# A change to a kernel

A Trainium2 kernel in raw Bass. Each change is traced through the code before it is run; then its result is given, and at the end why.

## The inputs

From the reference program:

~~~python
kernel_name = 'mk_hybrid_d1_jaxref_r8_1a0f43'
~~~

The reference program's inputs, by name, type and shape:

~~~text
L0_attn_a_x: float32 [2, 1024, 256]
L0_attn_a_Wq: float32 [256, 256]
L0_attn_a_Wk: float32 [256, 256]
L0_attn_a_Wv: float32 [256, 256]
L0_attn_a_Wo: float32 [256, 256]
L0_attn_b_attn_norm_w: float32 [256]
L0_attn_b_Wq: float32 [256, 256]
L0_attn_b_Wk: float32 [256, 256]
L0_attn_b_Wv: float32 [256, 256]
L0_attn_b_conv_q: float32 [256, 4]
L0_attn_b_conv_k: float32 [256, 4]
L0_attn_b_conv_v: float32 [256, 4]
L0_attn_b_Wbeta: float32 [32, 256]
L0_attn_b_out_norm_w: float32 [256]
L0_attn_b_Wout: float32 [256, 256]
L0_attn_b_mlp_norm_w: float32 [256]
L0_attn_b_Wgate: float32 [704, 256]
L0_attn_b_Wup: float32 [704, 256]
L0_attn_b_Wdown: float32 [256, 704]
L0_ffn_w_up_q: int32 [1024, 256]
L0_ffn_w_up_scale: float32 [1024, 4]
L0_ffn_b_up: float32 [1024]
L0_ffn_w_up_lora_a: float32 [256, 16]
L0_ffn_w_up_lora_b: float32 [16, 1024]
L0_ffn_w_down_q: int32 [256, 1024]
L0_ffn_w_down_scale: float32 [256, 16]
L0_ffn_b_down: float32 [256]
L0_ffn_w_down_lora_a: float32 [1024, 16]
L0_ffn_w_down_lora_b: float32 [16, 256]
~~~

## The kernel

This version passes the check below. Parts that the changes do not touch are left out, as marked.

~~~python
import concourse.bass as bass
from concourse import mybir
from contextlib import ExitStack
F32 = mybir.dt.float32
BF16 = mybir.dt.bfloat16
I32 = mybir.dt.int32
ACT = mybir.ActivationFunctionType
ALU = mybir.AluOpType
AX = mybir.AxisListType
B, T, D = 2, 1024, 256
H, DK = 32, 8
W = 128
NB = T // W
BT = B * W
KT = D // 128
HH = D // 128
HPH = H // HH
FF = 1024
FT = FF // 128
RANK = 16
QBLK = 64
INTER = 704
IT = (INTER + 127) // 128
TAPS = 4
C = 4
NC_ = W // C
VH = 2
VR = DK // VH
PAIRS_K = [(i, j) for i in range(1, C) for j in range(i)]
PAIRS_Q = [(i, j) for i in range(C) for j in range(i + 1)]
NPK, NPQ = len(PAIRS_K), len(PAIRS_Q)
PIECE_PAIRS = [(0, 0), (0, 1), (1, 0), (1, 1), (0, 2), (2, 0)]
SROWS = DK * len(PIECE_PAIRS)
MROW = SROWS
PADROW = SROWS + 3
BIG = 1e30
LOG_EXP_SET = "natural_log_exp_and_others"
LN_EPS, RMS_EPS, L2_MIN2 = 1e-5, 1e-6, 1e-24
HALF = FT // 2
# ... lines 40 to 46 stand in the diff
def layer_program(nc, a):
    with ExitStack() as ctx:
        def sb(name, shape, dt=F32):
            return ctx.enter_context(nc.sbuf_tensor(name, shape, dt))
        def sem(name):
            return ctx.enter_context(nc.semaphore(name))
        q_pieces = nc.dram_tensor("q_pieces", (NB, 3, HH, 128, B, W), BF16, kind="Internal").ap()
        k_pieces = nc.dram_tensor("k_pieces", (3, HH, 128, B, W + T), BF16, kind="Internal").ap()
        lane_q = nc.dram_tensor("lane_q", (B, HH, 128, W), F32, kind="Internal").ap()
        lane_k = nc.dram_tensor("lane_k", (B, HH, 128, W), F32, kind="Internal").ap()
        lane_v = nc.dram_tensor("lane_v", (B, HH, 128, W), F32, kind="Internal").ap()
        lane_o = nc.dram_tensor("lane_o", (B, HH, 128, W), F32, kind="Internal").ap()
        ident = sb("ident", [128, 128])
        ones = sb("ones", [128, 128])
# ... lines 61 to 75 left out
        wdown_b = sb("wdown_b", [128, IT, D])
        norm_w = sb("norm_w", [128, 3, KT])
        conv_w = sb("conv_w", [128, 3, HH, TAPS])
        w_up = sb("w_up", [128, KT, FF])
        w_dn = sb("w_dn", [128, FT, D])
        b_up = sb("b_up", [128, FT])
# ... lines 82 to 85 left out
        tok_c = sb("tok_c", [128, B, D])
# ... lines 87 to 94 left out
        stats_c = sb("stats_c", [128, B, 6])
        mv_c = sb("mv_c", [128, B, 2])
        lnv_c = sb("lnv_c", [128, B])
        rstd_c = sb("rstd_c", [128, B])
        rs_o = sb("rs_o", [128, BT])
# ... lines 100 to 103 left out
        z_c = sb("z_c", [128, B, D])
        hid = sb("hid", [128, FT, BT])
        hid_c = sb("hid_c", [128, HALF, BT])
        sqk = sb("sqk", [128, 2, HH * BT])
        conv = sb("conv", [128, 3, HH * BT])
# ... lines 109 to 121 left out
        o_rows = tok_c[:].rearrange("p b d -> p (b d)")
        rden = sb("rden", [128, HPH])
        raw = sb("raw", [128, 3, HH, B, TAPS - 1 + W])
# ... lines 125 to 129 left out
        tm = sb("tm", [128, NC_, C, C])
        mm_ = sb("mm_", [128, C, C, NC_])
        tmp_t = sb("tmp_t", [128, NC_, C])
        k_til = sb("k_til", [128, NC_, C, DK])
        tmp_k = prodk.rearrange("p h b q c -> p (h b q c)")[:, 0:NC_ * C * DK].rearrange("p (c i k) -> p c i k", i=C, k=DK)
        lane_buf = sb("lane_buf", [128, NC_ * VR * C * (DK + 1)])
        first = lane_buf[:].rearrange("p (c v i k) -> p c v i k", v=VR, i=C, k=DK + 1)
        tmp_v = sb("tmp_v", [128, NC_, VR, C])
        u_l = sb("u_l", [128, NC_, VR, C])
        pair_l = u_l[:].rearrange("p c v i -> p (c v i)").rearrange("p (a c) -> p a c", c=NC_)
        state = sb("state", [128, NC_ + 1, VR, DK, C + 1])
# ... lines 141 to 145 left out
        bank = [ctx.enter_context(nc.psum_tensor(f"bank{i}", [128, 512], F32)) for i in range(8)]
# ... lines 147 to 198 left out
        x1_ready = sem("x1_ready")
# ... lines 200 to 205 left out
        projb_done = sem("projb_done")
        raw_ready = sem("raw_ready")
# ... lines 208 to 235 left out
        var_c_ready = sem("var_c_ready")
        rstd_c_ready = sem("rstd_c_ready")
        tok_c_ready = sem("tok_c_ready")
# ... lines 239 to 253 left out
        inner = [(i, min(128, INTER - 128 * i)) for i in range(IT)]
# ... lines 255 to 276 left out
        s_dn = lane_buf[:, KT * FF:KT * FF + FT * D]
# ... lines 278 to 294 left out
        def _(sp):
# ... lines 296 to 299 left out
            sp.dma_start(q_dn.rearrange("p (k n) -> p k n", k=FT),
                         a["q_dn"].rearrange("(k p) n -> p k n", p=128)).then_inc(quant_in, 16)
            for half in range(128 // QBLK):
# ... lines 303 to 307 left out
                for k in range(FT):
# ... lines 309 to 340 left out
            def pieces_to_dram(n):
                sp.wait_ge(piece3, n * 2 + 2)
                for p in range(3):
# ... lines 344 to 346 left out
                    for hh in range(HH):
                        sp.dma_start(k_pieces[p, hh, :, :, bass.ds(n * W + W, W)],
                                     pieces[:, 1, p, hh * BT:(hh + 1) * BT].rearrange("p (b t) -> p b t", b=B)
# ... lines 350 to 365 left out
            def to_lanes_dma(n, after_c):
                sp.wait_ge(unit_ready, n * 2 + 2)
                sp.wait_ge(silu_ready, n * 3 + 3)
                for s, dst in enumerate((lane_q, lane_k, lane_v)):
                    for hh in range(HH):
                        sp.dma_start(dst[:, hh].rearrange("b p t -> p b t"),
                                     conv[:, s, hh * BT:(hh + 1) * BT].rearrange("p (b t) -> p b t", b=B)
# ... lines 373 to 382 left out
            def body(t, scan=True, following=True, front=True):
                n = t + 1
                if front:
                    load_x(t + 2, scan)
                if following:
                    for g in range(2):
                        load_max(n, g)
                    for g in range(2, NG):
                        sp.wait_ge(scores2, n * N_UNITS + (g - 1) * UPG)
# ... lines 392 to 397 left out
                if scan:
                    outputs_out(t)
                    outputs_in(t, front)
                if front:
                    if not scan:
                        sp.wait_ge(pieces_out, (t + 2) * 144 + 144)
                    for g in range(2):
                        sp.wait_ge(scores2, n * N_UNITS + (g + 3) * UPG)
                        load_stacks(t + 2, g)
                    load_residual(t + 2)
                if following:
                    to_lanes_dma(n, scan)
                if scan:
                    sp.wait_ge(out_ready, t + 1)
                    sp.dma_start(out_v[bass.ds(t, 1)].rearrange("n p b d -> (n p) b d"), z_c[:]
# ... lines 413 to 419 left out
            body(-1, scan=False)
# ... lines 421 to 426 left out
        def _(pool):
# ... lines 428 to 431 left out
            pool.memset(raw[:], 0.0).then_inc(zeroed, 1)
# ... lines 433 to 443 left out
            def first_terms(n):
                pool.wait_ge(scanned, n + 1)
                terms_of(pool, slice(0, NC_ // 2)).then_inc(terms_ready, 1)
            def ffn_bias(n):
                pool.wait_ge(x1_ready, n + 1)
# ... lines 449 to 452 left out
            def residual(n):
                pool.wait_ge(y_ready, n + 1)
                pool.tensor_tensor(x2_c[:], x2_c[:], z_c[:], ALU.add).then_inc(xy_ready, 1)
            def ffn_bias_c(n):
                pool.wait_ge(tok_c_ready, n * 2 + 2)
                for b in range(B):
                    last = pool.tensor_tensor(z_c[:, b], z_c[:, b], b_dn[:], ALU.add)
                last.then_inc(x3b_ready, 1)
            def til(n):
# ... lines 462 to 464 left out
                for j in range(C):
                    for i in range(j, C):
                        dst = first[:, :, :, i, DK] if j == 0 else tmp_v[:, :, :, i]
                        last = pool.tensor_tensor(dst, tm[:, :, i, j:j + 1].broadcast_to([128, NC_, VR]),
# ... lines 469 to 475 left out
            def body(t, scan=True, following=True):
                nonlocal steps
                steps = 0
                if scan:
# ... lines 480 to 482 left out
                if scan:
# ... lines 484 to 488 left out
            body(-1, scan=False)
# ... lines 490 to 494 left out
        def _(act):
# ... lines 496 to 511 left out
            def turn_next(n):
                act.wait_ge(turned_next, n + 1)
                act.copy(feat[:].rearrange("p k b t -> p (k b t)"), bank[7][:]).then_inc(feat_next, 1)
# ... lines 515 to 517 left out
            def turn_a(n, k):
                act.wait_ge(turned, n * 3 + k)
                act.copy(feat[:].rearrange("p k b t -> p (k b t)"), bank[0][:]).then_inc(feat_ready, 1)
            def turn_c(n, k):
                act.wait_ge(turned_c, n * 2 + k)
                act.copy(feat_c[:].rearrange("p k b t -> p (k b t)"), bank[7][:]).then_inc(feat_c_ready, 1)
            def hold(n):
                act.wait_ge(z_ready, n + 1)
                act.wait_ge(out_stored, n * 16 + 16)
                act.copy(z_c[:], z[:])
                act.copy(x2_c[:], x2[:]).then_inc(held, 1)
            def piece_first(n, after_p):
                for s in range(2):
# ... lines 531 to 534 left out
                    act.copy(pieces[:, s, 0], bank[6 + s][:]).then_inc(piece1, 1)
            def piece_second(n):
                for s in range(2):
                    act.wait_ge(rest1, n * 2 + s + 1)
                    act.copy(pieces[:, s, 1], rest[:, s]).then_inc(piece2, 1)
            def values_keep(n):
                act.wait_ge(qkv_done, n * 3 + 3)
                act.copy(v_next[:].rearrange("p b d -> p (b d)"), bank[2][:]).then_inc(v_kept, 1)
            def values_out(n):
                act.wait_ge(v_kept, n + 1)
                for b in range(B):
                    last = act.copy(v_ext[:, b, 1, :, 0:DK], v_next[:, b].rearrange("p (h d) -> p h d", d=DK))
                last.then_inc(v_done, 1)
            def max_rows(n, g):
                act.wait_ge(m_turned, n * NG + g + 1)
                act.copy(m_rows[:, g % 2], bank_b[0:3 * HPH, 0:W]).then_inc(m_copied, 1)
            def exp_of(n, g, v):
                u = g * UPG + v
# ... lines 553 to 555 left out
            def out_rows(n, g):
# ... lines 557 to 559 left out
                act.copy(o_rows, bank[5][:]).then_inc(o_copied, 1)
            def attention(n, after_c, front):
                for pair in range(NG // 2):
                    g = 2 * pair
                    if pair and front:
                        piece_second(n + 1)
                    max_rows(n, g)
                    for v in range(UPG):
                        exp_of(n, g, v)
                        if v == TURN_AT:
                            max_rows(n, g + 1)
                        if v == TURN_AT and pair == 0 and front:
                            norm_next(n + 1)
                    out_rows(n, g)
                    for v in range(UPG):
                        exp_of(n, g + 1, v)
                    out_rows(n, g + 1)
                    if pair == 0 and front:
                        turn_next(n + 1)
                        piece_first(n + 1, after_c)
                        values_keep(n + 1)
                done(act.copy(v_ext[:, :, 0, :, 0:DK], v_ext[:, :, 1, :, 0:DK]))
# ... lines 582 to 591 stand in the diff
            def norms_z(n):
                norm_a(n, 2)
                act.wait_ge(z_ready, n + 1)
                for b in range(B):
                    done(act.activation(sq[:], z[:, b], ACT.Square, accum_out=lnv[:, b:b + 1]))
                rsqrt(rstd[:], lnv[:], lnt[:], 1, 1.0 / D).then_inc(sq_rstd, 1)
# ... lines 598 to 610 stand in the diff
                act.activation(conv[:, s], conv[:, s], ACT.Silu).then_inc(silu_ready, 1)
                if s < 2:
                    act.wait_ge(silu_ready, n * 3 + s + 1)
                    act.activation(sqk[:, s], conv[:, s], ACT.Square).then_inc(sq_ready, 1)
            def l2_norms(n):
                for s in range(2):
                    act.wait_ge(ss_done, n * 2 + s + 1)
                    done(act.activation(sqk[:, s], bank[1 + s][:], ACT.Relu, bias=eps[:, 2:3]))
                    done(act.activation(sqk[:, s], sqk[:, s], ACT.Ln, bias=eps[:, 3:4]))
                    act.activation(sqk[:, s], sqk[:, s], ACT.Exp, scale=-0.5).then_inc(rn_ready, 1)
# ... lines 621 to 629 stand in the diff
                act.wait_ge(y_ready, n + 1)
                for b in range(B):
                    done(act.activation(sq[:], z_c[:, b], ACT.Square, accum_out=lnv_c[:, b:b + 1]))
                rsqrt(rstd_c[:], lnv_c[:], lnt_c[:], 1, 1.0 / D).then_inc(rstd_c_ready, 1)
            def gate_of(n, i):
                m = inner[i][1]
                act.wait_ge(gu_done, n * IT + i + 1)
                if i >= 2:
                    act.wait_ge(act_ready, n * IT + i - 1)
                act.activation(gate[0:m, i % 2], bank[6 + i % 2][0:m, 0:BT], ACT.Silu).then_inc(gate_ready, 1)
# ... lines 640 to 647 stand in the diff
                    act.activation(hid_c[:, i % HALF, :], bank[6 + i % 2][:, 0:BT], ACT.Relu,
                                   bias=b_up[:, i:i + 1]).then_inc(hid_c_ready, 1)
            def body(t, scan=True, following=True, front=True):
                nonlocal steps
                steps = 0
                n = t + 1
                if scan:
# ... lines 655 to 695 stand in the diff
            nc.scalar.preload_act_table_set(LOG_EXP_SET)
            norm_next(0)
            turn_next(0)
            piece_first(0, False)
            values_keep(0)
            values_out(0)
            piece_second(0)
            act.sem_clear(astep)
            body(-1, scan=False)
            with act.Fori(0, NB - 2) as t:
                body(t)
# ... lines 707 to 716 stand in the diff
            dve.tensor_copy(identb[:], ident[:])
            dve.tensor_copy(edge_mask[:], edge_mask_f[:])
            dve.tensor_copy(tri_mask[:], tri_mask_f[:]).then_inc(consts_cast, 1)
            dve.wait_ge(quant_in, 16 * (2 + 2 * (KT + FT)))
            dve.scalar_tensor_tensor(out=w_up[:].rearrange("p k n -> p (k n)"), in0=q_up, scalar=-7.5,
                                     in1=s_up, op0=ALU.add, op1=ALU.mult)
            dve.scalar_tensor_tensor(out=w_dn[:].rearrange("p k n -> p (k n)"), in0=q_dn, scalar=-7.5,
                                     in1=s_dn, op0=ALU.add, op1=ALU.mult).then_inc(vstep, 1)
            dve.wait_ge(vstep, 1)
            dve.wait_ge(lora_prod, 1)
            for k in range(KT):
                for c in range(2):
                    w = w_up[:, k, c * 512:(c + 1) * 512]
                    dve.tensor_tensor(w, w, bank[2 * k + c][:], ALU.add)
            for k in range(FT // 2):
                w = w_dn[:, 2 * k:2 * k + 2, :].rearrange("p a n -> p (a n)")
                dve.tensor_tensor(w, w, bank[4 + k][:], ALU.add).then_inc(lora_added, 1)
            dve.wait_ge(weights_in, 16 * (len(plain) + IT))
# ... lines 735 to 757 left out
            def variance(src, st, m_v, ready):
                for b in range(B):
                    last = dve.bn_stats(st[:, b], src[:, b])
                done(last)
                for b in range(B):
                    last = dve.bn_aggr(m_v[:, b], st[:, b])
                last.then_inc(ready, 1)
            def subtract_scale(src, dst, m_v, rs, rs_sem, rs_count):
                dve.wait_ge(rs_sem, rs_count)
                for b in range(B):
                    last = dve.tensor_scalar(dst[:, b], src[:, b], m_v[:, b, 0:1], rs[:, b:b + 1],
                                             ALU.subtract, ALU.mult)
                return last
            def normalise(src, dst, st, m_v, rs, ready, rs_sem, rs_count):
                variance(src, st, m_v, ready)
                return subtract_scale(src, dst, m_v, rs, rs_sem, rs_count)
            def norm_next_vars(n):
                dve.wait_ge(x_loaded, n * 16 + 16)
                variance(x_next, stats, mv, vars_next)
            def norm_next_apply(n):
                subtract_scale(x_next, tok_next, mv, rstd, rstd_next, n + 1).then_inc(tok_next_ready, 1)
# ... lines 779 to 786 left out
            def max_unit(n, u):
                g, v = divmod(u, UPG)
# ... lines 789 to 792 left out
            def max_piece(n, g, step, before):
                nm = nmx[:, g]
                if step == 0:
                    dve.wait_ge(max_done, n * N_UNITS + (g + 1) * UPG)
                    return mark(dve.tensor_scalar(nm, mx[:, g], -1.0, None, ALU.mult))
                dve.wait_ge(vstep, before)
                if step == 1:
                    return mark(dve.tensor_copy(mpieces[:, g, 0], nm))
                if step == 2:
                    return mark(dve.tensor_tensor(nm, nm, mpieces[:, g, 0], ALU.subtract))
                if step == 3:
                    return mark(dve.tensor_copy(mpieces[:, g, 1], nm))
                dve.tensor_tensor(mpieces[:, g, 2], nm, mpieces[:, g, 1], ALU.subtract).then_inc(mpieces_ready, 1)
                return None
# ... lines 807 to 815 left out
            def first_residual(n):
# ... lines 817 to 819 left out
                dve.nop().then_inc(x1_ready, 1)
                normalise(x1, tok, stats, mv, rstd, vars_ready, rstd_ready, n * 2 + 1).then_inc(tok_ready, 1)
            def second_residual(n, after_c, front):
# ... lines 823 to 830 left out
                normalise(x2, z, stats, mv, rstd, vars_ready, rstd_ready, n * 2 + 2).then_inc(z_ready, 1)
# ... lines 832 to 835 left out
            def convolve(n, s, front):
                dve.wait_ge(raw_ready, n * 3 + s + 1)
                if front and s == 0:
                    dve.wait_ge(pieces_out, n * 144 + 288)
                for tap in range(TAPS):
                    for hh in range(HH):
                        src = raw[:, s, hh, :, tap:tap + W]
                        dst = conv[:, s, hh * BT:(hh + 1) * BT].rearrange("p (b t) -> p b t", b=B)
# ... lines 844 to 849 left out
                    if tap < TAPS - 1:
                        done(last)
                last.then_inc(conv_ready, 1)
            def keep_taps():
                dve.tensor_copy(raw[:, :, :, :, 0:TAPS - 1].rearrange("p s h b t -> p (s h b) t"),
                                raw[:, :, :, :, W:W + TAPS - 1].rearrange("p s h b t -> p (s h b) t"))
# ... lines 856 to 863 left out
            def products(n):
                dve.wait_ge(unit_ready, n * 2 + 2)
                for hh in range(HH):
                    kk = conv[:, 1, hh * BT:(hh + 1) * BT].rearrange("p (b c i) -> p b i c", b=B, i=C)
                    qq = conv[:, 0, hh * BT:(hh + 1) * BT].rearrange("p (b c i) -> p b i c", b=B, i=C)
                    at = 0
                    for left, lo in ((kk, 1), (qq, 0)):
                        for i in range(lo, C):
                            m = i if lo else i + 1
                            for b in range(B):
                                last = dve.tensor_tensor(prodk[:, hh, b, at:at + m, :], kk[:, b, 0:m],
                                                         left[:, b, i:i + 1].broadcast_to([128, m, NC_]), ALU.mult)
                            at += m
                last.then_inc(prod_ready, 1)
            def inverse_head(n):
# ... lines 879 to 883 left out
                for at, (i, j) in enumerate(PAIRS_K):
                    dve.scalar_tensor_tensor(out=pair_l[:, at, :], in0=pair_l[:, at, :], scalar=-1.0,
                                             in1=bc[:, :, i], op0=ALU.mult, op1=ALU.mult)
                for at, (i, j) in enumerate(PAIRS_Q):
                    dve.tensor_copy(mm_[:, i, j, :], pair_l[:, NPK + at, :])
                done(dve.tensor_copy(state[:, 0, :, :, C], state[:, NC_, :, :, C]))
            def inverse_rows(n):
                for i in range(1, C):
                    for j in reversed(range(i)):
                        at = PAIRS_K.index((i, j))
                        g = pair_l[:, at, :].rearrange("p (c o) -> p c o", o=1).broadcast_to([128, NC_, j + 1])
# ... lines 895 to 897 left out
                        else:
                            done(dve.tensor_tensor(tmp_t[:, :, 0:j + 1], g, tm[:, :, j, 0:j + 1], ALU.mult))
                            done(dve.tensor_tensor(row, row, tmp_t[:, :, 0:j + 1], ALU.add))
                dve.nop().then_inc(tm_ready, 1)
            def til_keys(n):
                dve.wait_ge(lanes_in, n * 48 + 48)
                kc = k_l[:].rearrange("p k (c i) -> p c i k", i=C)
                for j in range(C):
                    for i in range(j, C):
                        last = dve.tensor_tensor(
                            (k_til if j == 0 else tmp_k)[:, :, i, :],
                            tm[:, :, i, j:j + 1].broadcast_to([128, NC_, DK]), kc[:, :, j, :], ALU.mult)
                    done(last)
                    if j:
                        done(dve.tensor_tensor(k_til[:, :, j:C, :], k_til[:, :, j:C, :],
                                               tmp_k[:, :, j:C, :], ALU.add))
            def between(n, at, before, front):
                if at in MAX_AT:
                    max_unit(n, MAX_AT.index(at))
                for g, start, stride in PIECES_AT:
                    if at in range(start, start + 5 * stride, stride):
                        return max_piece(n, g, (at - start) // stride, before)
                if at == OUT_AT[0]:
                    out_scale(n, 0)
                if at == OUT_AT[1]:
                    out_scale(n, 1)
                if front and at == NEXT_AT[0]:
                    norm_next_vars(n + 1)
                if front and at == NEXT_AT[1]:
                    norm_next_apply(n + 1)
                if front and at == REST_AT:
                    rests_first(n + 1)
                if front and at == REST2_AT:
                    rests_second(n + 1)
                return before
            def scan(n, lo, hi, following, front):
                kc = k_l[:].rearrange("p k (c i) -> p c k i", i=C)
                if lo == 0:
                    dve.wait_ge(til_ready, n + 1)
                other = None
                for c in range(lo, hi):
                    at = mark(dve.tensor_tensor(
# ... lines 940 to 944 left out
                    dve.wait_ge(vstep, at)
                    at = mark(dve.tensor_reduce(u_l[:, c], first[:, c], AX.X, ALU.add))
                    if following:
                        other = between(n + 1, 4 * c + 1, other, front)
                    dve.wait_ge(vstep, at)
                    at = mark(dve.tensor_tensor(
# ... lines 951 to 955 left out
                    dve.wait_ge(vstep, at)
                    at = mark(dve.tensor_reduce(state[:, c + 1, :, :, C], state[:, c], AX.X, ALU.add))
                    if following:
                        other = between(n + 1, 4 * c + 3, other, front)
                    dve.wait_ge(vstep, at)
                    if (c + 1) * (DK + 1) >= NC_ // 2 * (DK + C) > c * (DK + 1):
                        dve.nop().then_inc(scanned, 1)
                return other
            def reduce_terms(half):
                cs = slice(half * NC_ // 2, (half + 1) * NC_ // 2)
                return dve.tensor_reduce(o_l[:, :, cs], out_terms, AX.X, ALU.add)
            def behind_scan(n, has_scan, following, front, other):
                at = 4 * NC_
                def next_part(count):
                    nonlocal at, other
                    for _ in range(count):
                        if following:
                            other = between(n + 1, at, other, front)
                        at += 1
                next_part(LAST_AT + 1 - at)
                if has_scan:
                    dve.wait_ge(terms_ready, n + 1)
                    done(reduce_terms(0))
                    done(terms_of(dve, slice(NC_ // 2, NC_)))
                if following:
                    out_scale(n + 1, 2)
                if has_scan:
# ... lines 983 to 985 left out
            def output_norm(n):
                dve.wait_ge(ors_ready, n + 1)
                dve.wait_ge(oss_done, n + 1)
                for hh in range(HH):
                    last = dve.scalar_tensor_tensor(out=o_n[:, hh].rearrange("p b t -> p (b t)"),
                                                    in0=o_t[:, hh].rearrange("p b t -> p (b t)"), scalar=-1.0,
                                                    in1=rs_o[:], op0=ALU.mult, op1=ALU.mult)
                last.then_inc(on_ready, 1)
            def y_of(n):
                dve.wait_ge(wout_done, n + 1)
                dve.wait_ge(held, n + 1)
                dve.tensor_tensor(flat(z_c), bank[6][:], flat(z_c), ALU.add).then_inc(y_ready, 1)
            def y_tok(n):
                dve.wait_ge(rstd_c_ready, n * 2 + 1)
                dve.wait_ge(y_ready, n + 1)
                for b in range(B):
                    last = dve.tensor_scalar(tok_c[:, b], z_c[:, b], rstd_c[:, b:b + 1], None, ALU.mult)
                last.then_inc(tok_c_ready, 1)
            def act_of(n, i):
                m = inner[i][1]
                dve.wait_ge(gate_ready, n * IT + i + 1)
                if i == HALF:
                    dve.wait_ge(mlp_half, n + 1)
                dve.tensor_tensor(hid_c[0:m, i % HALF], bank[6 + i % 2][0:m, BT:2 * BT], gate[0:m, i % 2],
                                  ALU.mult).then_inc(act_ready, 1)
            def third_residual(n):
                dve.wait_ge(mlp_done, n + 1)
                dve.wait_ge(xy_ready, n + 1)
# ... lines 1014 to 1021 stand in the diff
                for b in range(B):
                    last = dve.tensor_tensor(z_c[:, b], bank[4 + b][:, 0:D], z_c[:, b], ALU.add)
                last.then_inc(out_ready, 1)
            def body(t, has_scan=True, following=True, front=True):
                nonlocal steps
                steps = 0
                n = t + 1
                other = scan(t, AHEAD, NC_, following, front) if has_scan else None
                if following and not has_scan:
                    for at in range(4 * NC_):
                        other = between(n, at, other, front)
                behind_scan(t, has_scan, following, front, other)
                if following:
                    dve.wait_ge(o_scaled, n * 4 + 4)
                    dve.nop().then_inc(tok_ready, 1)
                    first_residual(n)
                if has_scan:
                    output_norm(t)
                    y_of(t)
# ... lines 1041 to 1070 stand in the diff
                    til_keys(n)
                    scan(n, 0, AHEAD, False, False)
                if has_scan:
                    result(t)
                dve.sem_clear(vstep)
            norm_next_vars(0)
            norm_next_apply(0)
            rests_first(0)
            rests_second(0)
            dve.sem_clear(vstep)
            body(-1, has_scan=False)
            with dve.Fori(0, NB - 2) as t:
                body(t)
            body(NB - 2, front=False)
            body(NB - 1, following=False, front=False)
        @block.tensor
        def _(pe):
# ... lines 1088 to 1092 left out
            for k in range(FT):
# ... lines 1094 to 1096 left out
            pe.wait_ge(lora_added, FT // 2)
# ... lines 1098 to 1102 left out
            def turn(src, dst_bank):
                for k in range(KT):
                    for b in range(B):
                        at = (k * B + b) * W
                        last = pe.transpose(dst_bank[:, at:at + W], src[:, b, k * 128:(k + 1) * 128], ident[:])
                return last
            def turn_a(n, k):
                pe.wait_ge(tok_ready, n * 3 + k)
                turn(tok, bank[0]).then_inc(turned, 1)
                pe.wait_ge(feat_ready, n * 3 + k)
# ... lines 1113 to 1115 left out
            def turn_c(n, k):
                pe.wait_ge(tok_c_ready, n * 2 + k)
                turn(tok_c, bank[7]).then_inc(turned_c, 1)
# ... lines 1119 to 1124 left out
            def to_tokens_c(w, tiles, final):
                for b in range(B):
                    for k, m in tiles:
                        last = pe.matmul(bank[4 + b][:, 0:D], hid_c[0:m, k % HALF, b * W:(b + 1) * W],
                                         w[0:m, k, :], start=(k == 0), stop=(k == final))
                return last
            def queries_keys(n):
                pe.wait_ge(feat_next, n + 1)
                for s in range(2):
                    for hh in range(HH):
                        for k in range(KT):
                            last = pe.matmul(bank[6 + s][:, hh * BT:(hh + 1) * BT],
# ... lines 1137 to 1145 left out
            def scores_max(n, g, lo, hi):
                if lo == 0:
                    pe.wait_ge(stacks_in[g % 2], (n * (NG // 2) + g // 2 + 1) * 16 * STACK_DMAS)
                for v in range(lo, hi):
                    u = g * UPG + v
# ... lines 1151 to 1173 left out
            def scores(n, u):
                g, v = divmod(u, UPG)
# ... lines 1176 to 1182 left out
                for hp in range(2):
                    for kb in range(2):
                        at = (hp * 2 + kb) * W
                        last = pe.matmul(pb[:, at:at + W], k_stack[:, g % 2, 2 * v + hp, kb * W:(kb + 1) * W],
# ... lines 1187 to 1189 left out
            def values(n, u):
                g, v = divmod(u, UPG)
# ... lines 1192 to 1201 left out
                if v == UPG - 1:
                    last.then_inc(pv_done, 1)
            def turn_out(n, g):
                pe.wait_ge(o_copied, n * NG + g + 1)
                if g % 2 == 0:
                    pe.wait_ge(m_copied, n * NG + g + 2)
                else:
                    pe.wait_ge(o_scaled, n * NG + g)
                for j in range(4):
                    last = pe.transpose(bank[0][:, j * W:(j + 1) * W], o_rows[:, j * W:(j + 1) * W], ident[:])
                last.then_inc(o_turned, 1)
            def attention(n, after_c, front):
                for pair in range(NG // 2):
                    g = 2 * pair
                    if pair and front:
                        pe.wait_ge(v_kept, n + 2)
                    scores_max(n, g, 0, UPG)
                    scores_max(n, g + 1, 0, MAX_TURN_AT)
                    turn_max(n, g)
                    scores_max(n, g + 1, MAX_TURN_AT, UPG)
                    if pair == 0:
# ... lines 1223 to 1225 left out
                    u0, u1 = 2 * pair * UPG, (2 * pair + 2) * UPG
                    if pair and front:
                        pe.wait_ge(rest1, n * 2 + 4)
                    scores(n, u0)
                    scores(n, u0 + 1)
                    for u in range(u0 + 1, u1 + 1):
                        if u + 1 < u1:
                            scores(n, u + 1)
                        if u == u0 + TURN_AT:
                            turn_max(n, g + 1)
                        values(n, u - 1)
                        if u == u0 + UPG + 2:
                            turn_out(n, g)
                        if u == u0 + UPG + 5 and pair == 0 and front:
# ... lines 1240 to 1253 stand in the diff
                        last = pe.matmul(bank[1 + i % 2][:, 0:BT], w_up[:, k, i * 128:(i + 1) * 128],
                                         f[:, k], start=(k == 0), stop=(k == KT - 1))
                    last.then_inc(hid_done, 1)
            def ffn_down(n):
                pe.wait_ge(hid_ready, n * FT + FT)
                to_tokens(bank[3], hid, w_dn, [(k, 128) for k in range(FT)]).then_inc(ffn_done, 1)
            def beta_in(n):
                for b in range(B):
                    for k in range(KT):
                        last = pe.matmul(bank[4][:, 0:W], wbeta[:, k, b, :], feat[:, k, b, :],
                                         start=(b == 0 and k == 0), stop=(b == B - 1 and k == KT - 1))
                last.then_inc(projb_done, 1)
            def delta_in(n):
                for s in range(3):
                    for hh in range(HH):
                        for k in range(KT):
                            last = pe.matmul(bank[1 + s][:, hh * BT:(hh + 1) * BT],
                                             wqkv_b[:, k, s * D + hh * 128:s * D + (hh + 1) * 128],
                                             f[:, k], start=(k == 0), stop=(k == KT - 1))
                    last.then_inc(projb_done, 1)
            def square_sums(n):
                for s in range(2):
                    pe.wait_ge(raw_ready, n * 3 + s + 1)
                    pe.wait_ge(sq_ready, n * 2 + s + 1)
                    pe.matmul(bank[1 + s][:], head_sum[:], sqk[:, s], start=True, stop=True).then_inc(ss_done, 1)
            def pairs(n):
                pe.wait_ge(prod_ready, n + 1)
                pe.wait_ge(raw_ready, n * 3 + 3)
                for hh in range(HH):
                    for b in range(B):
                        g = b * HH + hh
                        last = pe.matmul(bank[3][:], to_lanes[:, g], prodk[:, hh, b].rearrange("p a c -> p (a c)"),
                                         start=(hh == 0 and b == 0), stop=(hh == HH - 1 and b == B - 1))
                last.then_inc(pairs_done, 1)
            def output_sums(n):
                pe.wait_ge(osq_ready, n + 1)
                for hh in range(HH):
                    last = pe.matmul(bank[6][:, 0:BT], ones[:], o_n[:, hh].rearrange("p b t -> p (b t)"),
# ... lines 1292 to 1298 left out
            def gate_up(n, i):
# ... lines 1300 to 1303 left out
                if i >= 2:
                    pe.wait_ge(act_ready, n * IT + i - 1)
                for g in range(2):
                    for k in range(KT):
                        last = pe.matmul(bank[6 + i % 2][0:m, g * BT:(g + 1) * BT],
# ... lines 1309 to 1311 left out
            def mlp_down(n, half, following):
                if half == 0:
                    if following:
                        pe.wait_ge(beta_exp, n + 2)
                    pe.wait_ge(act_ready, n * IT + HALF)
                    to_tokens_c(wdown_b, inner[:HALF], IT - 1).then_inc(mlp_half, 1)
                else:
                    pe.wait_ge(act_ready, n * IT + IT)
                    to_tokens_c(wdown_b, inner[HALF:], IT - 1).then_inc(mlp_done, 1)
            def ffn_c_up(n, lo, hi):
                for i in range(lo, hi):
                    if i == 0:
                        pe.wait_ge(feat_c_ready, n * 2 + 2)
                    if i >= 2:
                        pe.wait_ge(hid_c_ready, n * FT + i - 1)
                    for k in range(KT):
                        last = pe.matmul(bank[6 + i % 2][:, 0:BT], w_up[:, k, i * 128:(i + 1) * 128],
                                         fc[:, k], start=(k == 0), stop=(k == KT - 1))
                    last.then_inc(hid_c_done, 1)
            def ffn_c_down(n, half):
                pe.wait_ge(hid_c_ready, n * FT + (half + 1) * HALF)
                to_tokens_c(w_dn, [(k, 128) for k in range(half * HALF, (half + 1) * HALF)], FT - 1
                            ).then_inc((ffn_c_half, ffn_c_done)[half], 1)
            def body(t, scan=True, following=True, front=True):
# ... lines 1336 to 1344 stand in the diff
                if scan:
                    turn_c(t, 1)
                    gate_up(t, 0)
                    gate_up(t, 1)
                if following:
                    turn_a(n, 3)
                    beta_in(n)
                    delta_in(n)
                if scan:
# ... lines 1354 to 1369 stand in the diff
            turn_next(0)
            queries_keys(0)
            values_in(0)
            body(-1, scan=False)
            with pe.Fori(0, NB - 2) as t:
                body(t)
            body(NB - 2, front=False)
            body(NB - 1, following=False, front=False)
def kernel(**inputs):
    import numpy as np
    import ml_dtypes
    import concourse.bacc as bacc
    from concourse.bass_utils import run_bass_kernel_spmd
    g = {k: np.asarray(v) for k, v in inputs.items()}
# ... lines 1384 to 1386 left out
    ar = {
# ... lines 1388 to 1395 left out
        "conv_w": np.stack([g[Bp + n].reshape(HH, 128, TAPS).transpose(1, 0, 2)
# ... lines 1397 to 1437 left out
~~~

## The check

Each version is built for the chip and then run in the instruction-level simulator with its race detector on. The run must end, and the outputs must be finite and agree with the reference within bounds. A version can fail by a data race, a semaphore race, a deadlock, NaN or inf, wrong values, a read of memory that it has not written, or a refusal by the build. The simulator fills memory that was never written with NaN and refuses most reads of bytes that still belong to an earlier tile.

## Change 1, to the kernel above

~~~diff
--- before.py
+++ after.py
@@ -40,7 +40,7 @@
 SUB = 32
 SPAN = W + SUB
 VE = 16
-MAX_TURN_AT = 5
+MAX_TURN_AT = 4
 TURN_AT = 2
 UPG = HPH // 2
 NG = B * HH
@@ -582,10 +582,11 @@
                 if front:
                     values_out(n + 1)
                 turn_a(n, 1)
-            def ffn(n):
+            def ffn_start(n):
                 norm_a(n, 1)
                 turn_a(n, 2)
-                for i in range(FT):
+            def ffn(n, lo, hi):
+                for i in range(lo, hi):
                     act.wait_ge(hid_done, n * FT + i + 1)
                     act.activation(hid[:, i, :], bank[1 + i % 2][:, 0:BT], ACT.Relu,
                                    bias=b_up[:, i:i + 1]).then_inc(hid_ready, 1)
@@ -598,13 +599,12 @@
             def beta_exp_of(n):
                 act.wait_ge(projb_done, n * 4 + 1)
                 act.activation(beta_l[:], bank[4][:, 0:W], ACT.Exp, scale=-1.0).then_inc(beta_exp, 1)
-            def raw_of(n):
-                for s in range(3):
-                    act.wait_ge(projb_done, n * 4 + s + 2)
-                    for hh in range(HH):
-                        last = act.copy(raw[:, s, hh, :, TAPS - 1:],
-                                        bank[1 + s][:, hh * BT:(hh + 1) * BT].rearrange("p (b t) -> p b t", b=B))
-                    last.then_inc(raw_ready, 1)
+            def raw_of(n, s):
+                act.wait_ge(projb_done, n * 4 + s + 2)
+                for hh in range(HH):
+                    last = act.copy(raw[:, s, hh, :, TAPS - 1:],
+                                    bank[1 + s][:, hh * BT:(hh + 1) * BT].rearrange("p (b t) -> p b t", b=B))
+                last.then_inc(raw_ready, 1)
             def silu_twice(n, s):
                 act.wait_ge(conv_ready, n * 3 + s + 1)
                 done(act.activation(conv[:, s], conv[:, s], ACT.Silu))
@@ -621,9 +621,10 @@
             def pairs_out(n):
                 act.wait_ge(pairs_done, n + 1)
                 act.copy(pair_l.rearrange("p a c -> p (a c)"), bank[3][:]).then_inc(pairs_copied, 1)
-            def output_norm(n):
+            def output_squares(n):
                 act.wait_ge(o_in, n * 32 + 32)
                 act.activation(o_n, o_t, ACT.Square).then_inc(osq_ready, 1)
+            def output_rstd(n):
                 act.wait_ge(oss_done, n + 1)
                 rsqrt(rs_o[:], bank[6][:, 0:BT], rs_o[:], 1, 1.0 / D).then_inc(ors_ready, 1)
             def y_norm(n):
@@ -640,8 +641,8 @@
             def norm_c(n):
                 act.wait_ge(var_c_ready, n + 1)
                 rsqrt(rstd_c[:], mv_c[:, :, 1], lnv_c[:], 0, 1.0).then_inc(rstd_c_ready, 1)
-            def ffn_c(n):
-                for i in range(FT):
+            def ffn_c(n, lo, hi):
+                for i in range(lo, hi):
                     act.wait_ge(hid_c_done, n * FT + i + 1)
                     if i == HALF:
                         act.wait_ge(ffn_c_half, n + 1)
@@ -655,41 +656,55 @@
                     hold(t)
                 if following:
                     attention(n, scan, front)
-                    ffn(n)
-                if scan:
-                    output_norm(t)
+                    ffn_start(n)
+                    ffn(n, 0, 2)
+                if scan:
+                    output_squares(t)
+                if following:
+                    ffn(n, 2, 6)
+                if scan:
+                    output_rstd(t)
+                if following:
+                    ffn(n, 6, FT)
+                if scan:
                     y_norm(t)
                     turn_c(t, 1)
                 if following:
                     norms_z(n)
                     turn_a(n, 3)
                     beta_exp_of(n)
+                    raw_of(n, 0)
+                    raw_of(n, 1)
                 if scan:
                     gate_of(t, 0)
                     gate_of(t, 1)
                 if following:
-                    raw_of(n)
+                    raw_of(n, 2)
+                if scan:
+                    gate_of(t, 2)
+                if following:
                     silu_twice(n, 0)
                 if scan:
-                    gate_of(t, 2)
                     gate_of(t, 3)
                 if following:
                     silu_twice(n, 1)
                 if scan:
                     gate_of(t, 4)
+                if following:
+                    silu_twice(n, 2)
+                if scan:
                     gate_of(t, 5)
-                if following:
-                    silu_twice(n, 2)
                 nc.scalar.preload_act_table_set(LOG_EXP_SET)
                 if following:
                     l2_norms(n)
                 if scan:
                     norm_c(t)
+                    turn_c(t, 2)
+                    ffn_c(t, 0, HALF)
                 if following:
                     pairs_out(n)
                 if scan:
-                    turn_c(t, 2)
-                    ffn_c(t)
+                    ffn_c(t, HALF, FT)
                 act.sem_clear(astep)
             act.wait_ge(consts_in, 16 * len(consts))
             act.wait_ge(weights_in, 16 * (len(plain) + IT))
@@ -707,10 +722,11 @@
             body(NB - 2, front=False)
             body(NB - 1, following=False, front=False)
         AHEAD = 4
-        MAX_AT = [16 + 2 * k for k in range(2 * UPG)] + [116 + 2 * k for k in range(2 * UPG)]
-        PIECES_AT = [(0, 33, 2), (1, 48, 1), (2, 133, 2), (3, 148, 1)]
-        OUT_AT, NEXT_AT, REST_AT, REST2_AT = (84, 100), (46, 62), 106, 112
-        LAST_AT = 152
+        AHEAD = 4
+        MAX_AT = [16 + k for k in range(2 * UPG)] + [96 + k for k in range(2 * UPG)]
+        PIECES_AT = [(0, 25, 1), (1, 32, 1), (2, 105, 1), (3, 112, 1)]
+        OUT_AT, NEXT_AT, REST_AT, REST2_AT = (66, 86), (37, 48), 91, 103
+        LAST_AT = 4 * NC_
         @block.vector
         def _(dve):
             dve.wait_ge(consts_in, 16 * len(consts))
@@ -1014,8 +1030,9 @@
                 for b in range(B):
                     last = dve.tensor_tensor(z_c[:, b], bank[4 + b][:, 0:D], x2_c[:, b], ALU.add)
                 done(last)
-                normalise(z_c, tok_c, stats_c, mv_c, rstd_c, var_c_ready, rstd_c_ready, n * 2 + 2
-                          ).then_inc(tok_c_ready, 1)
+                variance(z_c, stats_c, mv_c, var_c_ready)
+            def third_apply(n):
+                subtract_scale(z_c, tok_c, mv_c, rstd_c, rstd_c_ready, n * 2 + 2).then_inc(tok_c_ready, 1)
             def result(n):
                 dve.wait_ge(ffn_c_done, n + 1)
                 dve.wait_ge(x3b_ready, n + 1)
@@ -1041,30 +1058,29 @@
                     y_tok(t)
                 if following:
                     second_residual(n, has_scan, front)
-                if has_scan:
-                    act_of(t, 0)
-                    act_of(t, 1)
                 if following:
                     beta_of(n)
                     convolve(n, 0, front)
                 if has_scan:
-                    act_of(t, 2)
+                    act_of(t, 0)
                 if following:
                     convolve(n, 1, front)
                 if has_scan:
-                    act_of(t, 3)
-                    act_of(t, 4)
+                    act_of(t, 1)
+                    act_of(t, 2)
                 if following:
                     convolve(n, 2, front)
+                    keep_taps()
                 if has_scan:
-                    act_of(t, 5)
-                if following:
-                    keep_taps()
+                    for i in range(3, IT):
+                        act_of(t, i)
+                    third_residual(t)
+                if following:
                     units(n)
+                if has_scan:
+                    third_apply(t)
                 if following:
                     products(n)
-                if has_scan:
-                    third_residual(t)
                 if following:
                     inverse_head(n)
                     inverse_rows(n)
@@ -1240,14 +1256,16 @@
                             turn_next(n + 1)
                     if pair == 0 and front:
                         queries_keys(n + 1)
+                    turn_out(n, g + 1)
+                    if pair == 0 and front:
                         values_in(n + 1)
-                    turn_out(n, g + 1)
                 turn_a(n, 1)
                 to_tokens(bank[1], f, wo_a, [(k, 128) for k in range(KT)]).then_inc(wo_done, 1)
-            def ffn_up(n):
-                turn_a(n, 2)
-                pe.wait_ge(x1_ready, n + 1)
-                for i in range(FT):
+            def ffn_up(n, lo, hi):
+                if lo == 0:
+                    turn_a(n, 2)
+                    pe.wait_ge(x1_ready, n + 1)
+                for i in range(lo, hi):
                     if i >= 2:
                         pe.wait_ge(hid_ready, n * FT + i - 1)
                     for k in range(KT):
@@ -1336,9 +1354,12 @@
                 n = t + 1
                 if following:
                     attention(n, scan, front)
-                    ffn_up(n)
+                    ffn_up(n, 0, HALF)
                 if scan:
                     output_sums(t)
+                if following:
+                    ffn_up(n, HALF, FT)
+                if scan:
                     output_product(t)
                 if following:
                     ffn_down(n)
@@ -1354,16 +1375,16 @@
                     for i in range(2, HALF + 1):
                         gate_up(t, i)
                     mlp_down(t, 0, following)
+                if following:
+                    square_sums(n)
+                if scan:
                     gate_up(t, HALF + 1)
-                if following:
-                    square_sums(n)
-                if scan:
                     mlp_down(t, 1, following)
-                if following:
-                    pairs(n)
-                if scan:
                     turn_c(t, 2)
                     ffn_c_up(t, 0, HALF + 2)
+                if following:
+                    pairs(n)
+                if scan:
                     ffn_c_down(t, 0)
                     ffn_c_up(t, HALF + 2, FT)
                     ffn_c_down(t, 1)
~~~

### Trace

1. The diff, in order.
 - `MAX_TURN_AT` 5 → 4: the place on the PE queue where `turn_max(n, g)` splits the score loop of group g+1.
 - ACT `ffn` splits into `ffn_start` and `ffn(n, lo, hi)`: `hid`, banks 1/2, `hid_done`, `hid_ready`.
 - `raw_of(n, s)` handles one s per call: banks 1..3, `projb_done`, `raw_ready`.
 - `output_norm` on ACT splits into `output_squares` and `output_rstd`: `o_n`, `rs_o`, bank 6, `osq_ready`, `oss_done`, `ors_ready`.
 - `ffn_c(n, lo, hi)`: `hid_c`, banks 6/7.
 - ACT body is reordered.
 - DVE `AHEAD` is doubled; `MAX_AT`, `PIECES_AT`, `OUT_AT`, `NEXT_AT`, `REST_AT`, `REST2_AT` and `LAST_AT` change.
 - `third_residual` splits, adding `third_apply`: `z_c`, `tok_c`, `var_c_ready`, `tok_c_ready`.
 - DVE body is reordered, with `keep_taps` earlier.
 - PE: `values_in` moves after `turn_out(n, g + 1)`; `ffn_up(n, lo, hi)`; `output_sums` between its halves; `square_sums` before `gate_up(HALF+1)`; `pairs` after `turn_c(t, 2)` and `ffn_c_up(0, 6)`.

2. Constants. H=32, HH=2 give HPH=16, UPG=8, NG=4. W=128, C=4 give NC_=32. HALF=4, FT=8, IT=6. So the new `MAX_AT` is 16..31 for units 0..15 and 96..111 for units 16..31. Pieces: g0 25..29, g1 32..36, g2 105..109, g3 112..116.

3. Are all slots visited? `scan` begins at c=AHEAD=4, so at 16; the printed calls are `4 * c + 1` and `4 * c + 3`, the even ones sit in lines left out. `behind_scan` does `next_part(LAST_AT + 1 - at)` = 129-128 = 1 slot. The highest slot used is 116. The body at t=-1 visits `range(4 * NC_)`, 0..127. OUT 66/86, NEXT 37/48 and REST 91/103 lie outside all piece ranges, so the early `return max_piece(...)` hides none of them.

4. Piece steps: step 0 waits `max_done` for (g+1)*8. For g0 at slot 25, units 0..7 occupied slots 16..23, so the units precede it. Steps 1..4 wait on `before`, the mark of the preceding slot, because stride is 1. That is consistent.

5. Does the interleave of DVE units and pieces agree with PE's new split? PE for pair 0 runs `scores_max(n, 0, 0, 8)`, `scores_max(n, 1, 0, MAX_TURN_AT)`, `turn_max(n, 0)`, then `scores_max(n, 1, MAX_TURN_AT, 8)`. `between` runs `max_unit` first and then the piece of the same slot. DVE's order from slot 24 is:
 - 24: unit 8 (g1 v0)
 - 25: unit 9 (v1), g0 step 0
 - 26: unit 10 (v2), step 1
 - 27: unit 11 (v3), step 2
 - 28: unit 12 (v4), step 3
 - 29: unit 13 (v5), step 4, the only one with `.then_inc(mpieces_ready, 1)`.

6. The same table for the passing constants, to test the model: units at 16+2k put unit 8 at 32, 9 at 34, 10 at 36, 11 at 38, 12 at 40; g0 pieces at 33, 35, 37, 39, 41. Before step 4 at 41 DVE needs units 8..12, that is v0..v4. `MAX_TURN_AT = 5` issues exactly v0..v4 before `turn_max`. The model agrees with the old value, which had no slack.

7. With the new constants DVE needs v0..v5 before step 4, while PE offers only v0..v3 before `turn_max(n, 0)`. DVE stops at slot 28 in `max_unit` for unit 12, whose scores PE has not issued; step 3 and step 4 of g0 are behind it. PE sits in `turn_max(n, 0)`, which turns the maxima pieces of g0. The wait lines inside `max_unit` (789-792) and `turn_max` are left out. Yet unit 12 must consume scores that only `scores_max` v=4 produces, and the third piece of the maxima is put into `mpieces[:, g, 2]` only by step 4, so a correct passing kernel needs both waits. Vector's queue is strict FIFO by the Trainium skill's tensor engine page, and PE keeps its matmuls in program order, so neither side can step around.

8. Could another engine release it? ACT `max_rows(n, 0)` waits `m_turned`, which follows `turn_max`. Nothing on ACT, Pool or SP computes the scores or the maxima pieces. The cycle is DVE unit 12 → PE v4 → PE `turn_max(0)` → `mpieces_ready` → DVE step 4 → DVE unit 12. It is already met at `body(-1, scan=False)` / `body(-1, has_scan=False)`, n=0.

9. Pair 1 repeats it: units 24..31 at 104..111, g2 step 4 at 109 after unit 29 (v5), PE again offering v0..v3.

10. Remaining places. ACT/PE `ffn`: `ffn_up(n, 0, 4)` at i=3 needs `hid_ready` 2, given by `ffn(n, 0, 2)`. `output_sums` needs `osq_ready`, next on ACT. `ffn_up(4, 8)` starts with `hid_ready` 3, from `ffn(n, 2, 6)`. `output_rstd` needs `oss_done`, already issued by then. No cycle here.

11. Gates: `gate_up(2)` needs `act_ready` 1, from `act_of(0)` after `convolve(0)`, fed by `raw_of(n, 0)`. `gate_up(4)` needs 3, from `act_of(2)`. `mlp_down(0)` needs 4, from `act_of(3)` after `convolve(2)`, which needs `raw_of(n, 2)`, issued before `gate_of(2)`. `square_sums` needs `sq_ready` 2, given by `silu_twice(1)` before `gate_of(4)`. `gate_up(5)` then needs `act_ready` 4. All progress.

12. Tail: `norm_c` waits `var_c_ready`, which DVE gives before `units`; `units` needs `l2_norms`, ahead of `norm_c` on ACT. `third_apply` then releases `turn_c(t, 2)`. `ffn_c_up(0, 6)` at i=5 needs `hid_c_ready` 4, which `ffn_c(t, 0, HALF)` supplies before `pairs_out`. `pairs` writes bank 3 after waiting `raw_ready` 3, past its last reader.

13. `keep_taps` writes columns 0..2 of `raw`; taps 0..2 of each `convolve` are closed by `done(last)`, and tap 3 reads columns 3 and up. No overlap.

14. Weighing: the reordered bodies look sound on the printed lines. The cycle in steps 5-8 does not depend on timing and is met in the very first block, before any later access could matter. The forecast is a deadlock between the PE and vector queues around `turn_max(0, 0)`. The remaining doubt is the unprinted waits.

Verdict before the run: it deadlocks (chance of passing: 5 in 100).

### Result

The version deadlocked.

~~~text
DeadlockException: Deadlock detected!
simulate(): machine quiescent with 64 timeline(s) still parked — deadlock:
  core 0 I-139: parked on SemWait { wait: SyncWait { sync_type: semaphore, id: 142, ant_name: Some("m_copied"), wait_mode: sem_ge_imm, wait_value: Some(1), wait_reg: None }, receive_overhead_ns: 0 }
  core 0 I-1840: parked on SemWait { wait: SyncWait { sync_type: semaphore, id: 138, ant_name: Some("scores1"), wait_mode: sem_ge_imm, wait_value: Some(13), wait_reg: None }, receive_overhead_ns: 7 }
  core 0 I-4007: parked on SemWait { wait: SyncWait { sync_type: semaphore, id: 140, ant_name: Some("mpieces_ready"), wait_mode: sem_ge_imm, wait_value: Some(1), wait_reg: None }, receive_overhead_ns: 29 }
[cut]
~~~

## Trying a fix

Steps 5 to 8 found this cycle. `scores1` at 13 is the parked wait for unit 12, and `mpieces_ready` at 1 is the wait in `turn_max(0, 0)`; `m_copied` at 1 follows them. The message is cut. `MAX_TURN_AT` must cover v0..v5, also for pair 1.

~~~diff
--- before.py
+++ after.py
@@ -41,5 +41,5 @@
 SPAN = W + SUB
 VE = 16
-MAX_TURN_AT = 4
+MAX_TURN_AT = 6
 TURN_AT = 2
 UPG = HPH // 2
~~~

With 6, PE issues units 8..13 before `turn_max(0, 0)`, and units 24..29 before the turn of g2, which is all that DVE takes before step 4 at slots 29 and 109. The slots stay as the change set them. The risk is an unprinted bank or wait in `scores_max` or `turn_max` that counts on an odd split, or a fault in the reordered bodies that the first block hid. The printed counts show none. Chance of passing: 80 in 100.

The patched version passed the check.

The patched version passes, so the cycle is gone for both pairs, and the reordered bodies pass with it; it was not run on a chip. The patch cures the fault with one constant. It gives up the earlier turn that 5 → 4 asked for: `turn_max` for groups 0 and 2 now follows v5. That the `mpieces_ready` wait stands in `turn_max` was inferred from left-out lines. The printed slot tables are another place to mend: moving `MAX_AT` and `PIECES_AT` so that only v0..v3 stand before step 4 of g0 and g2, and all units of g1 and g3 before their own step 0, would keep the value 4.

## Why change 1 failed

An in-order queue must issue, before its own wait, all of its work that the other in-order queue consumes before giving the signal. The rule rests on the code's order, with in-order vector and matmul queues from the Trainium skill's tensor engine page. Before the change, step 4 at slot 41 followed only v0..v4, which `MAX_TURN_AT = 5` supplied exactly. A chip would hang as well (not run).

The trace in hindsight. The forecast was right, by the right cause. Steps 5 to 7 decided it. Step 1 says "`AHEAD` is doubled": the line is only repeated, and the value stays 4, as step 3 uses it. Step 7 inferred the waits in the left-out bodies of `max_unit` and `turn_max`; the message bears out that both counts are waited for. The pair 1 cycle of step 9 was never reached in the failing run, and the new constant covers it too. Steps 10 to 13 found no fault, and the patched version keeps those reorderings and passes.

To carry over. When a producer's split point and a consumer's slot tables change together, list the consumer's order up to the signal the producer waits for, including which call comes first within a shared slot, and count the units it needs against those issued before the wait.
